# A change to a kernel

A Trainium2 kernel in raw Bass. Each change is traced through the code before it is run; then its result is given, and at the end why.

## The inputs

From the reference program:

~~~python
kernel_name = 'mk_prb_d2_jaxref_r4_e6f30c'
~~~

The reference program's inputs, by name, type and shape:

~~~text
L0_attn_x: float32 [8, 512, 256]
L0_attn_Wq: float32 [256, 1024]
L0_attn_bq: float32 [1024]
L0_attn_Wk: float32 [256, 1024]
L0_attn_bk: float32 [1024]
L0_attn_Wv: float32 [256, 1024]
L0_attn_bv: float32 [1024]
L0_attn_Wo: float32 [1024, 256]
L0_attn_bo: float32 [256]
L0_ffn_weight_int8: int8 [256, 256]
L0_ffn_weight_scale: float32 [256, 1]
L0_ffn_bias: float32 [256]
L1_attn_compare_left: float32 [256, 64]
L1_attn_compare_right: float32 [256, 64]
L1_attn_threshold: float32 [1]
L1_attn_gate_bias: float32 [1]
L1_ffn_W_r: float32 [256, 256]
L1_ffn_W_k: float32 [256, 256]
L1_ffn_W_v: float32 [256, 256]
L1_ffn_mu_r: float32 [256]
L1_ffn_mu_k: float32 [256]
~~~

## The kernel

This version passes the check below. Parts that the changes do not touch are left out, as marked.

~~~python
import concourse.bass as bass
from concourse import mybir
from contextlib import ExitStack
NB = 8
SQ = 512
D = 256
H = 16
L = 64
P = 128
NT = SQ // P
KT = D // P
NP = H // 2
NQ = NP // 2
NPH = 2 * NB * NQ
NR = NB * NP
AHEAD = 5
# ... lines 17 to 22 left out
G_Q, G_K, G_V, G_O, G_L, G_R, G_WR, G_WK, G_WV = range(9)
NG = 9
PAIR = {G_Q: slice(1, 3), G_K: slice(0, 4, 3)}
HL = L // 2
C_QK = 0
C_V = C_QK + KT * NP * D
C_O = C_V + KT * H * L
C_LR = C_O + NP * D
C_WR = C_LR + KT * 4 * L
C_WK = C_WR + KT * D
C_WV = C_WK + KT * D
C_END = C_WV + KT * D
V_BV, V_BO, V_FB, V_FS, V_MUR, V_MUK, V_END = 0, 8, 10, 12, 14, 16, 18
def build(nc, x_d, weights_d, w8_d, bqk_d, vec_d, thr_d, gate_d, tab_d, out_d):
# ... lines 37 to 45 left out
    with ctx:
        def sb(name, shape, dt):
            return ctx.enter_context(nc.sbuf_tensor(name, shape, dt))
        def sem(name):
            return ctx.enter_context(nc.semaphore(name))
        x_sb = sb("x_sb", [P, NB * NT, D], f32)
# ... lines 52 to 54 left out
        w8 = sb("w8", [P, KT, D], bf16)
# ... lines 56 to 65 left out
        fbow = sb("fbow", [P, D], f32)
        wsxw = sb("wsxw", [P, D], f32)
# ... lines 68 to 70 left out
        nbx = sb("nbx", [P, NB * NT], f32)
# ... lines 72 to 79 left out
        bvs = sb("bvs", [P, NP], f32)
# ... lines 81 to 90 left out
        arena = sb("arena", [P, ARENA], f32)
# ... lines 92 to 101 left out
        WST_AT = OTH_AT + NO * SQ + KT * SQ + KT * SQ // 2 + 2 * D
# ... lines 103 to 126 left out
        fft = carve(2 * D)
        wst_qk = pr_all[:, 0:C_V]
        tabraw = ptf_all[:, 0:2 * SQ].rearrange("p (a s) -> p a s", a=2)
        w8st = ptf_all[:, 2 * SQ:2 * SQ + 2 * KT * D].bitcast(i32)
        wst_v = oth_all[:, 0:C_O - C_V]
        wst_r = carve(C_LR - C_O)
        xn1 = [a[:, C_O - C_V:].rearrange("p (t d) -> p t d", t=NT) for a in (oth_all, otl_all)]
# ... lines 134 to 136 left out
        def columns(b):
# ... lines 138 to 141 left out
            return columns_of(oth_all[:, C_O - C_V:] if b == NB - 1 else xqf_all)
# ... lines 143 to 146 left out
        xn3 = carve(NT * D).rearrange("p (t d) -> p t d", t=NT)
        xn3h = [carve(NT * D, f16).rearrange("p (t d) -> p t d", t=NT) for _ in range(2)]
        xn3l = [carve(NT * D, f16).rearrange("p (t d) -> p t d", t=NT) for _ in range(2)]
# ... lines 150 to 169 left out
        y3 = carve(KT * SQ).rearrange("p (w s) -> p w s", w=2)
        carve = carver(WST_AT)
        kr = carve(KT * SQ).rearrange("p (k s) -> p k s", k=KT)
        kk = carve(KT * SQ).rearrange("p (k s) -> p k s", k=KT)
        st3 = sb("st3", [P, NT, 6], f32)
        mv3 = sb("mv3", [P, NB * NT, 2], f32)
        nw3 = sb("nw3", [P, 3, NB * NT], f32)
        nm3 = sb("nm3", [P, 2, NT], f32)
        x_loaded = [sem(f"x_loaded{b}") for b in range(NB)]
        wqk_loaded = sem("wqk_loaded")
        wv_loaded = sem("wv_loaded")
        wo_loaded = sem("wo_loaded")
        wr_loaded = sem("wr_loaded")
        tab_loaded = sem("tab_loaded")
        b_loaded = sem("b_loaded")
        c_loaded = sem("c_loaded")
        vec_loaded = sem("vec_loaded")
        stored = [sem(f"stored{u}") for u in range(2)]
# ... lines 188 to 193 stand in the diff
        xtl_done = sem("xtl_done")
        x_sent = [sem(f"x_sent{u}") for u in range(2)]
        x_in = [sem(f"x_in{u}") for u in range(2)]
        diag_done = sem("diag_done")
        rows_mm = sem("rows_mm")
        amax_done = sem("amax_done")
        wmax_done = sem("wmax_done")
        omax_done = sem("omax_done")
        ones_set = sem("ones_set")
        spread_out = sem("spread_out")
        spread_in = sem("spread_in")
        wt_mm = sem("wt_mm")
        gdiag_done = sem("gdiag_done")
        wall_done = sem("wall_done")
        dset = sem("dset")
        qk_hi = sem("qk_hi")
        qk_lo = sem("qk_lo")
        wv_hi = sem("wv_hi")
        wv_lo = sem("wv_lo")
# ... lines 213 to 216 left out
        w8_done = sem("w8_done")
# ... lines 218 to 306 left out
        wv_h = wh[:, C_V:C_O].rearrange("p (k n c) -> p k n c", k=KT, n=NP)
        wv_l = wl[:, C_V:C_O].rearrange("p (k n c) -> p k n c", k=KT, n=NP)
        wo_h = wh[:, C_O:C_LR].rearrange("p (n c) -> p n c", n=NP)
        wo_l = wl[:, C_O:C_LR].rearrange("p (n c) -> p n c", n=NP)
        lr_h = wh[:, C_LR:C_WR].rearrange("p (k a c) -> p k a c", k=KT, a=2)
        lr_l = wl[:, C_LR:C_WR].rearrange("p (k a c) -> p k a c", k=KT, a=2)
        def ffn_w(w, c):
            return w[:, c:c + KT * D].rearrange("p (k c) -> p k c", k=KT)
        def freed(n):
            if n < NO:
                return 0
            b, p = (n - NO) // NP, (n - NO) % NP
            return 16 * b + 8 + p + 1
        def staged(g):
            if g in (G_Q, G_K):
                return wst_qk.rearrange("p (a q c) -> p a q c", q=4, c=L)[:, :, PAIR[g], :]
            if g in (G_L, G_R):
                return wst_r[:, 0:C_WR - C_LR].rearrange("p (k a c) -> p k a c", k=KT, a=2)[:, :, g - G_L:g - G_L + 1, :]
            a = {G_V: wst_v, G_O: wst_r, G_WR: wst_r[:, C_WR - C_LR:C_WK - C_LR],
                 G_WK: wst_r[:, C_WK - C_LR:C_WV - C_LR], G_WV: wst_r[:, C_WV - C_LR:C_END - C_LR]}[g]
# ... lines 327 to 336 left out
        def wgroup(w, g):
            if g in (G_Q, G_K):
                return w[:, C_QK:C_V].rearrange("p (a q c) -> p a q c", q=4, c=L)[:, :, PAIR[g], :]
            if g in (G_L, G_R):
                return w[:, C_LR:C_WR].rearrange("p (k a c) -> p k a c", k=KT, a=2)[:, :, g - G_L:g - G_L + 1, :]
            a, b = {G_V: (C_V, C_O), G_O: (C_O, C_LR), G_WR: (C_WR, C_WK), G_WK: (C_WK, C_WV),
                    G_WV: (C_WV, C_END)}[g]
            return w[:, a:b].unsqueeze(1).unsqueeze(1)
        spread = wl[:, C_LR:C_LR + 2 * 5 * P].bitcast(f32)
        pj, wo, sx, sy, sz, pt0, pt1, ob = banks
        def two_rows(a):
            return a[:].unsqueeze(1).broadcast_to([P, 2, D])
        def o_bank(f):
            return wo if f < AHEAD else pj
        s_tile = {3: sx[:, 0:512], 0: sy[:, 0:128], 2: sy[:, 128:512], 1: sz[:, 0:256]}
        S_BANK = {1: 1, 0: 2, 2: 2, 3: 3}
        def made(per, n, k=0):
            return per * n + k + 1 if n >= 0 else 0
        def absent3(n):
            return not 0 <= n < NB
        @block.sync
        def _(sp):
            def load_rows(b):
                sp.dma_start(x_sb[:, b * NT:(b + 1) * NT, :], x_v[:, b * NT:(b + 1) * NT, :]).then_inc(x_loaded[b], 16)
            load_rows(0)
            sp.dma_start(vec[:], vec_d).then_inc(vec_loaded, 16)
            for k in range(KT):
                half = slice(k * C_V // KT, (k + 1) * C_V // KT)
                sp.dma_start(wst_qk[:, half], weights_d[:, half]).then_inc(wqk_loaded, 16)
            sp.dma_start(tabraw[:], tab_d).then_inc(tab_loaded, 16)
            b4 = bqk_d.rearrange("(q p c e r) -> r q p c e", q=NQ, p=2, c=4, e=2)
            for h in range(4):
                for a, c in ((0, 1 + h % 2), (1, 3 * (h % 2))):
# ... lines 370 to 385 stand in the diff
                sp.wait_ge(xth_done, KT * b + KT)
                sp.dma_start(xscr[b, 0], columns(b)[0]).then_inc(x_sent[b % 2], 16)
                sp.wait_ge(xtl_done, KT * b + KT)
                sp.dma_start(xscr[b, 1], columns(b)[1]).then_inc(x_sent[b % 2], 16)
            def fetch_columns(b):
                u = b % 2
                sp.wait_ge(x_sent[u], 32 * (NB // 2 - 1))
                sp.wait_ge(v_mm, NP * (b - 1))
                sp.wait_ge(xq_step, 3 * (b - 2) + 1)
                for c in range(2):
                    sp.dma_start(xs[u][c][:], xscr[b, c]).then_inc(x_in[u], 16)
            def move_queries(quad, par):
                f = 2 * quad
                after(sp, q_in[par], 64 * (quad // 2))
                for piece, tile, made_by, sent in ((0, hi_e, hie_done, hie_sent), (1, hi_o, hio_done, hio_sent),
                                                   (2, lo_e, loe_done, loe_sent), (3, lo_o, loo_done, loo_sent)):
                    sp.wait_ge(made_by, f + 1)
                    sp.dma_start(scr[par, 0, piece], tile).then_inc(sent, 16)
                after(sp, s_done, 12 * (quad - 1))
# ... lines 405 to 431 left out
            for quad in range(NB * NQ):
# ... lines 433 to 454 left out
                if quad == 7:
                    sp.wait_ge(wo_lo, 4)
                    sp.dma_start(wst_r, weights_d[:, C_LR:C_END]).then_inc(wr_loaded, 16)
            for b in range(NB):
                for u in range(2):
                    rows = slice(b * NT + 2 * u, b * NT + 2 * u + 2)
                    after(sp, o3_done, made(2, b, u))
                    sp.dma_start(out_v[:, rows, :], x_sb[:, rows, :]).then_inc(stored[u], 16)
# ... lines 463 to 465 left out
        def _(pool):
# ... lines 467 to 470 left out
            for m in (ident, identb):
                pool.affine_select(out=m[:], in_=m[:], compare_op=ALU.not_equal, fill=1.0, base=0,
                                   pattern=[[-1, P]], channel_multiplier=1).then_inc(consts, 1)
            pool.affine_select(out=maskb[:], in_=maskb[:], compare_op=ALU.is_ge, fill=MASKED, base=0,
# ... lines 475 to 479 left out
            for g, by, dsts in ((G_Q, L ** -0.5, (cosq, sinq)), (G_K, 1.0, (cosk, sink))):
# ... lines 481 to 514 left out
            def add_bias(b, h):
                if b == 0 and h == 0:
                    pool.wait_ge(fb_done, 1)
                tiles = x_sb[:, b * NT + 2 * h:b * NT + 2 * h + 2, :]
                pool.tensor_tensor(tiles, tiles, two_rows(fbow), ALU.add).then_inc(fb_done, 1)
            def add_ffn(b, h):
                pool.wait_ge(f_done, 2 * b + h + 1)
                pool.wait_ge(fb_done, 2 * b + h + 2)
                tiles = x_sb[:, b * NT + 2 * h:b * NT + 2 * h + 2, :]
                pool.tensor_tensor(tiles, tiles, fft.rearrange("p (t d) -> p t d", t=2), ALU.add).then_inc(fx_done, 1)
            def ring(n):
                b, r = n // NP - 1, n % NP
                normalise(n, 1, n % 2)
                rotate(n + AHEAD - 1)
                low_e(n + AHEAD - 1)
                low_o(n + AHEAD - 1)
# ... lines 531 to 533 left out
                if n == NP + 2:
                    add_ffn(0, 0)
                elif b >= 0 and r % 4 == 1 and n > NP + 1:
                    add_ffn(b, r // 4)
            for n in range(-AHEAD, NR):
# ... lines 539 to 558 left out
            def add_gated(n, w):
# ... lines 560 to 564 left out
                tiles = x_sb[:, n * NT + 2 * w:n * NT + 2 * w + 2, :]
                pool.tensor_tensor(tiles, tiles, y3[:, w].rearrange("p (t d) -> p t d", t=2), ALU.add).then_inc(yx_done, 1)
# ... lines 567 to 584 left out
                mix_before(n + 2, 2)
            pool.wait_ge(xf3_zero, 1)
            mix_before(0, 0)
            mix_before(0, 1)
            for h in range(2):
                add_ffn(NB - 1, h)
            mix_before(0, 2)
            for n in range(-1, NB):
                body3(n, n % 2)
        @block.scalar
        def _(act):
            act.wait_ge(consts, 6)
            act.activation(nm3[:, 0, 0:1], ident[:, 0:1], ACT.Exp)
            def columns_high(b, k):
                act.wait_ge(xt1_done, KT * b + k + 1)
                if 3 <= b < NB - 1:
                    act.wait_ge(x_sent[(b - 1) % 2], 32 * ((b - 1) // 2))
                if b == NB - 1:
                    act.wait_ge(amax_done, b)
# ... lines 604 to 621 stand in the diff
            for g in (G_Q, G_K):
# ... lines 623 to 632 stand in the diff
                    act.wait_ge(setup_done, 3)
                    for c in (2 * n - 12, 2 * n - 11):
                        part = slice(c * SQ, (c + 1) * SQ)
                        act.activation(wh[:, C_O:C_LR][:, part], wst_r[:, part], ACT.Copy, scale=inv[:, G_O:G_O + 1]).then_inc(wo_hi, 1)
                elif 24 <= n < 24 + NG - G_L:
                    act.wait_ge(setup_done, 4)
                    weights_high(G_L + n - 24, wr_hi)
            def high_e(f):
                if no_phase(f):
                    return
                act.wait_ge(r0_done, f + 1)
                after(act, hie_sent, 16 * f)
                act.activation(hi_e, r_e, ACT.Copy).then_inc(hie_done, 1)
            def high_o(f):
                if no_phase(f):
                    return
                act.wait_ge(r1_done, f + 1)
                after(act, hio_sent, 16 * f)
                act.activation(hi_o, r_o, ACT.Copy).then_inc(hio_done, 1)
            def v_whole(n):
# ... lines 653 to 655 left out
                act.activation(vf.rearrange("p t c -> p (t c)"), pj[:], ACT.Copy).then_inc(vf_done, 1)
            def exps(n, h, par, tiles):
# ... lines 658 to 660 left out
                for i in tiles:
                    act.wait_ge(max_done, 4 * (2 * n + h) + {1: 1, 0: 3, 2: 3, 3: 4}[i])
                    act.activation(pr[slot][:, OFF[i]:OFF[i + 1]], s_tile[i], ACT.Exp, bias=nm[:, slot, i:i + 1],
                                   accum_out=sm[:, slot, i:i + 1]).then_inc(exp_done, 1)
            def pt_whole(n, j, h=0):
# ... lines 666 to 668 left out
                act.activation(ptf[h][:, TOFF[j]:TOFF[j + 1]], (pt0, pt1)[h][:, 0:P * (NT - j)], ACT.Copy).then_inc(ptf_done[h], 1)
            def out_high(n):
# ... lines 671 to 674 left out
                if n == NP:
                    act.wait_ge(x_sent[1], 32 * (NB // 2 - 1))
                act.activation(oth[:, n % NO], ob[:], ACT.Identity, bias=bvs[:, n % NP:n % NP + 1]).then_inc(oth_done, 1)
            def ring(n):
# ... lines 679 to 683 left out
                high_e(n + AHEAD - 1)
# ... lines 685 to 687 left out
                high_o(n + AHEAD - 1)
                pt_whole(n, 1)
                exps(n + 1, 0, e, (3,))
                if 0 <= n < NB - 1:
                    normal_rows(n + 1, (0,))
# ... lines 693 to 696 left out
                if 0 <= n < NB - 1:
                    normal_rows(n + 1, (1,))
# ... lines 699 to 702 left out
                if 0 <= n < NB - 1:
                    normal_rows(n + 1, (2, 3))
            for n in range(-AHEAD, NR + 1):
                ring(n)
            def rows_high(n, par):
# ... lines 708 to 711 left out
                act.activation(xn3h[par], xn3, ACT.Copy).then_inc(xn3h_done, 1)
            def xt_high(n, k):
# ... lines 714 to 717 left out
                act.activation(xt3h[:, k, :], banks[2 + k][:], ACT.Copy).then_inc(xt3h_done, 1)
            def xt_whole(n, k):
# ... lines 720 to 722 left out
                act.activation(xf3[:, k, 1:SQ + 1], banks[2 + k][:], ACT.Copy).then_inc(xf3_done, 1)
            def side_high(n, s):
# ... lines 725 to 728 left out
                act.activation((ls3, rh3)[s], banks[2 + s][:], ACT.Copy).then_inc(lrh_done, 1)
            def exp3(n, i, par):
# ... lines 731 to 734 left out
                act.activation(pr3[:, par, i, :], banks[2 + i % 2][:], ACT.Exp, bias=nb3[:, par, i:i + 1], scale=sc_c[:, 0:1],
                               accum_out=sm3[:, par, i:i + 1]).then_inc(exp3_done, 1)
            def pt3_high(n, j):
# ... lines 738 to 741 left out
                act.activation(pt3h[:, j, :], banks[j % 2][:], ACT.Copy).then_inc(pt3h_done, 1)
            def mix_high(n, a):
# ... lines 744 to 747 left out
                act.activation(mixh[:, a, :], mix[:, a, :], ACT.Copy).then_inc(mixh_done, 1)
            def receptance_tanh(n, k, par):
# ... lines 750 to 753 left out
                act.activation(rg[par][:, k, :], banks[6 + k][:], ACT.Tanh, scale=sc_hr[:, 0:1]).then_inc(er_done, 1)
            def key_relu(n, k):
# ... lines 756 to 758 left out
                act.activation(kr[:, k, :], banks[6 + k][:], ACT.Relu, scale=sc[:, G_WK:G_WK + 1]).then_inc(kr_done, 1)
            def key_square(n, k):
# ... lines 761 to 764 left out
                act.activation(kk[:, k, :], kr[:, k, :], ACT.Square).then_inc(kk_done, 1)
            def key_high(n, k):
# ... lines 767 to 770 left out
                act.activation(kkh[:, k, :], kk[:, k, :], ACT.Copy).then_inc(kkh_done, 1)
# ... lines 772 to 802 left out
        def _(dve):
# ... lines 804 to 809 left out
            def root_guess(s, base, var, y0, t1):
                dve.tensor_scalar(t1, var, EPS, None, ALU.add).then_inc(s, 1)
                dve.wait_ge(s, base + 1)
                dve.tensor_scalar(y0.bitcast(u32), t1.bitcast(u32), 1, None, ALU.logical_shift_right).then_inc(s, 1)
                dve.wait_ge(s, base + 2)
                dve.tensor_scalar(y0.bitcast(i32), y0.bitcast(i32), -1.0, float(0x5F3759DF), ALU.mult, ALU.add).then_inc(s, 1)
                dve.wait_ge(s, base + 3)
            def root_step(s, base, r, y0, t1, t2):
                dve.tensor_tensor(t2, y0, y0, ALU.mult).then_inc(s, 1)
                dve.wait_ge(s, base + 4 + 3 * r)
                dve.scalar_tensor_tensor(out=t2, in0=t2, scalar=-0.5, in1=t1, op0=ALU.mult, op1=ALU.mult).then_inc(s, 1)
                dve.wait_ge(s, base + 5 + 3 * r)
                dve.scalar_tensor_tensor(out=y0, in0=t2, scalar=1.5, in1=y0, op0=ALU.add, op1=ALU.mult).then_inc(s, 1)
                dve.wait_ge(s, base + 6 + 3 * r)
            STAT_STEPS = 2 * NT
            ROOT_STEPS = 3 + 3 * NEWTON
            def statistics(tile, turn):
                base = STAT_STEPS * turn
                for c in range(NT):
                    dve.bn_stats(st3[:, c, :], x_sb[:, tile + c, :]).then_inc(st3_step, 1)
                for c in range(NT):
                    dve.wait_ge(st3_step, base + c + 1)
                    dve.sem_inc(dve_passed, 1)
                    dve.bn_aggr(mv3[:, tile + c, :], st3[:, c, :]).then_inc(st3_step, 1)
                dve.wait_ge(st3_step, base + STAT_STEPS)
            def roots(tiles, turn, parts=range(NEWTON + 1)):
                y0, t1, t2 = nw3[:, 0, tiles], nw3[:, 1, tiles], nw3[:, 2, tiles]
                for part in parts:
                    if part == 0:
                        root_guess(d1, turn * ROOT_STEPS, mv3[:, tiles, 1], y0, t1)
                    else:
                        root_step(d1, turn * ROOT_STEPS, part - 1, y0, t1, t2)
            def normal_rows(b, out, done, count):
                for c in range(NT):
                    last = dve.tensor_scalar(out[:, c, :], x_sb[:, b * NT + c, :],
                                             mv3[:, b * NT + c, 0:1], nw3[:, 0, b * NT + c:b * NT + c + 1],
                                             ALU.subtract, ALU.mult)
                last.then_inc(done, count)
            def row_sums(b):
                dve.wait_ge(x_loaded[b], 16)
                statistics(b * NT, b)
            def inverse_roots(batches, turn):
                tiles = slice(batches.start * NT, batches.stop * NT)
                roots(tiles, turn)
                dve.scalar_tensor_tensor(out=nbx[:, tiles], in0=mv3[:, tiles, 0], scalar=-1.0, in1=nw3[:, 0, tiles],
                                         op0=ALU.mult, op1=ALU.mult).then_inc(roots_done, 1)
            def row_maximum(b):
                dve.wait_ge(xn1_done, NT * (b + 1))
                dve.tensor_reduce(amax[:, b:b + 1], xn1[b % 2], AX.XY, ALU.max, apply_absolute_value=True).then_inc(amax_done, 1)
# ... lines 859 to 865 left out
            def over_partitions(count, turn):
                dve.wait_ge(wt_mm, turn + 1)
                link(dset, dve.tensor_reduce(gmax[0:count], ob[0:count, 0:P], AX.X, ALU.max))
                dve.tensor_scalar(gdiag[0:count, 0:count], ident[0:count, 0:count], gmax[0:count, 0:1], None,
                                  ALU.mult).then_inc(gdiag_done, 1)
# ... lines 871 to 886 left out
            def weights_low(g, hi, done):
                dve.wait_ge(*hi)
                dve.scalar_tensor_tensor(out=wgroup(wl, g), in0=staged(g), scalar=inv[:, g:g + 1], in1=wgroup(wh, g),
                                         op0=ALU.mult, op1=ALU.subtract).then_inc(done, 1)
            def pairs_low(g, e):
                for i, (src, (high, low)) in enumerate(halves(g)):
                    if i // 2 == e:
                        dve.wait_ge(qk_hi, 4 * (g - G_Q) + i + 1)
                        for head in range(2):
                            last = dve.scalar_tensor_tensor(out=low[:, :, head], in0=src[:, :, head], scalar=inv[:, g:g + 1],
                                                            in1=high[:, :, head], op0=ALU.mult, op1=ALU.subtract)
                last.then_inc(qk_lo, 1)
            def bias_rows():
                dve.wait_ge(consts, 6)
                dve.wait_ge(vec_loaded, 16)
                link(dset, dve.tensor_tensor(fbo[:], vec[:, V_BO:V_BO + KT], vec[:, V_FB:V_FB + KT], ALU.add))
                for k in range(KT):
                    dve.tensor_scalar(diag[:, k], ident[:], fbo[:, k:k + 1], None, ALU.mult)
                    last = dve.tensor_scalar(diag[:, KT + k], ident[:], vec[:, V_FS + k:V_FS + k + 1], None, ALU.mult)
                last.then_inc(diag_done, 1)
            dve.memset(ones[:], 1.0).then_inc(ones_set, 1)
# ... lines 908 to 915 stand in the diff
                columns_low(0, k)
            over_partitions(2, 0)
            weight_scale(slice(G_Q, G_V), 0)
            dve.wait_ge(b_loaded, 16 * 16)
            for g in (G_Q, G_K):
                dve.tensor_scalar(bcol[:, :, g - G_Q], bcol[:, :, g - G_Q], inv[:, g:g + 1], None, ALU.mult)
            pairs_low(G_Q, 0)
            pairs_low(G_Q, 1)
            def normalised(n):
                if absent3(n):
                    return
                after(dve, tr3_mm, made(2, n - 1, 1))
                after(dve, xn3l_done, made(1, n - 1))
                normal_rows(n, xn3, xn3_done, 1)
            def early(n):
                if n == NR - 2:
# ... lines 932 to 956 stand in the diff
                dve.scalar_tensor_tensor(out=wl[:, C_O:C_LR][:, part], in0=wst_r[:, part], scalar=inv[:, G_O:G_O + 1],
                                         in1=wh[:, C_O:C_LR][:, part], op0=ALU.mult, op1=ALU.subtract).then_inc(wo_lo, 1)
            def part_maximum(c):
                dve.wait_ge(wo_loaded, 16)
                dve.tensor_reduce(omax[:, c:c + 1], wst_r[:, c * SQ:(c + 1) * SQ], AX.X, ALU.max,
                                  apply_absolute_value=True).then_inc(omax_done, 1)
            def first_gap(n):
                if 0 <= n < NB:
                    row_maximum(n)
                if n == NB - 1:
                    dve.wait_ge(amax_done, NB)
                    dve.tensor_reduce(xmax1[:], amax[:], AX.X, ALU.max).then_inc(xm_done, 1)
                elif n == 8:
                    low_part(0)
                elif n == 9:
                    quantise(0, 1)
                elif n == 10:
                    low_part(2)
                elif n == 20:
                    column_maximum(slice(G_L, NG), 4)
# ... lines 977 to 983 stand in the diff
                    part_maximum(n + 1)
                elif n == 5:
                    column_maximum(slice(G_O, G_L), 2)
                    weight_scale(slice(G_O, G_L), 2)
                    dve.tensor_tensor(sc_vo[:], sc[:, G_V:G_V + 1], sc[:, G_O:G_O + 1], ALU.mult)
                elif n == 8:
                    low_part(1)
                elif n == 9:
                    quantise(0, 2)
                elif n == 10:
                    low_part(3)
                elif 13 <= n < 17:
                    if n == 13:
                        dve.wait_ge(wr_loaded, 16)
                        weight_maximum(slice(G_L, G_WR))
                    else:
                        weight_maximum(slice(G_WR + n - 14, G_WR + n - 13))
                elif n == 20:
                    weight_scale(slice(G_L, NG), 4)
                elif n == 21:
                    dve.scalar_tensor_tensor(out=sc_c[:], in0=sc[:, G_L:G_L + 1], scalar=D ** -0.5, in1=sc[:, G_R:G_R + 1],
                                             op0=ALU.mult, op1=ALU.mult)
                    dve.tensor_scalar(sc_hr[:], sc[:, G_WR:G_WR + 1], 0.5, None, ALU.mult)
                elif n == 22:
                    link(dset, dve.tensor_tensor(thr_c[:], inv[:, G_L:G_L + 1], inv[:, G_R:G_R + 1], ALU.mult))
                    dve.scalar_tensor_tensor(out=thr_c[:], in0=thr_c[:], scalar=D ** 0.5, in1=thr[:], op0=ALU.mult, op1=ALU.mult)
                elif n == 23:
                    dve.tensor_scalar(sc_hv[:], sc[:, G_WV:G_WV + 1], 0.5, None, ALU.mult)
                    dve.tensor_scalar(omu[:], vec[:, V_MUR:V_MUR + 4], -1.0, 1.0, ALU.mult, ALU.add)
# ... lines 1013 to 1019 stand in the diff
                elif n == 9:
                    quantise(0, 3)
            def input_scale():
                dve.wait_ge(spread_in, 16 * 2)
                link(dset, dve.tensor_reduce(xscale[:], spread[:, 0:P], AX.X, ALU.max))
                link(dset, dve.tensor_scalar(xscale[:], xscale[:], 1.0 / 127.0, EPS, ALU.mult, ALU.max))
                link(dset, dve.reciprocal(rscale[:], xscale[:]))
                dve.wait_ge(fb_done, 1)
                link(dset, dve.tensor_scalar(wsxw[:], wsxw[:], xscale[:, 0:1], None, ALU.mult))
            def even_terms(f):
                if no_phase(f):
                    return
                odd, quad = f % 2, f // 2 % NQ
                bias, (c, z) = bcol[:, quad, odd, 0:1], ((cosq, sinq), (cosk, sink))[odd]
                dve.wait_ge(e_mm, f + 1)
                if f < 2:
                    dve.wait_ge(tab_done, f + 1)
                after(dve, r0_done, f)
                dve.scalar_tensor_tensor(out=t_ec, in0=pj[:], scalar=bias, in1=c[:], op0=ALU.add, op1=ALU.mult)
                after(dve, r1_done, f)
                dve.scalar_tensor_tensor(out=t_es, in0=pj[:], scalar=bias, in1=z[:], op0=ALU.add, op1=ALU.mult).then_inc(te_done, 1)
            def odd_terms(f):
# ... lines 1042 to 1044 left out
                bias, (c, z) = bcol[:, quad, odd, 1:2], ((cosq, sinq), (cosk, sink))[odd]
                dve.wait_ge(o_mm, f + 1)
                src = o_bank(f)[:]
                dve.scalar_tensor_tensor(out=t_os, in0=src, scalar=bias, in1=z[:], op0=ALU.add, op1=ALU.mult)
                dve.scalar_tensor_tensor(out=t_oc, in0=src, scalar=bias, in1=c[:], op0=ALU.add, op1=ALU.mult).then_inc(to_done, 1)
            def maxima(n, h, par, tiles):
# ... lines 1051 to 1053 left out
                for i in tiles:
# ... lines 1055 to 1067 left out
            def out_low(n):
# ... lines 1069 to 1071 left out
                dve.scalar_tensor_tensor(out=otl[:, n % NO], in0=ob[:], scalar=bvs[:, n % NP:n % NP + 1], in1=oth[:, n % NO],
                                         op0=ALU.add, op1=ALU.subtract).then_inc(otl_done, 1)
            def quantise(b, step):
# ... lines 1075 to 1080 left out
                elif step == 1:
                    dve.wait_ge(xq_step, 3 * b + 1)
                    dve.tensor_scalar(xqf, xqf, rscale[:, 0:1], 127.0, ALU.mult, ALU.min).then_inc(xq_step, 1)
                elif step == 2:
                    dve.wait_ge(xq_step, 3 * b + 2)
                    dve.tensor_scalar(xqf, xqf, -128.0, MAGIC, ALU.max, ALU.add).then_inc(xq_step, 1)
                else:
                    dve.wait_ge(xq_step, 3 * b + 3)
                    if b == 0:
                        dve.wait_ge(x_sent[0], 32 * (NB // 2 - 1))
                    dve.tensor_scalar(xq, xqf, MAGIC, None, ALU.subtract).then_inc(xq_done, 1)
            def ffn_part(b, h, bank):
                dve.wait_ge(f_mm, 2 * b + h + 1)
                after(dve, fx_done, 2 * b + h)
                dve.tensor_tensor(fft.rearrange("p (t d) -> p t d", t=2), bank[:].rearrange("p (t d) -> p t d", t=2), two_rows(wsxw),
                                  ALU.mult).then_inc(f_done, 1)
            def residual(b, h, bank):
                dve.wait_ge(wo_mm, 16 * b + 8 * h + 8)
                dve.wait_ge(fx_done, 2 * b + h + 1)
                tiles = x_sb[:, b * NT + 2 * h:b * NT + 2 * h + 2, :]
                dve.scalar_tensor_tensor(out=tiles, in0=bank[:].rearrange("p (t d) -> p t d", t=2), scalar=sc_vo[:, 0:1], in1=tiles,
                                         op0=ALU.mult, op1=ALU.add).then_inc(x1_done, 1)
            def row_statistics(b):
                dve.wait_ge(x1_done, 2 * b + 2)
                statistics(b * NT, b + NB)
            def ring(n):
                b, r, e = n // NP, n % NP, (n + 1) % 2
                tail = b >= 1
                maxima(n + 1, 0, e, (1,))
                out_low(n - 1)
                first_gap(n)
                maxima(n + 1, 0, e, (0, 2))
                pt_whole(n, 0)
                if n == NP + 2 or tail and r % 4 == 0 and n > NP:
                    ffn_part(b - 1, r // 4, wo)
                maxima(n + 1, 0, e, (3,))
                if 1 <= n < NB:
                    columns_low(n, 0)
                pt_whole(n, 1)
                second_gap(n)
                even_terms(n + AHEAD)
                inverse(n + 1, 0, e)
                maxima(n + 1, 1, e, (1,))
                pt_whole(n, 2)
                maxima(n + 1, 1, e, (0, 2))
                if 1 <= n < NB:
                    columns_low(n, 1)
                maxima(n + 1, 1, e, (3,))
                pt_whole(n, 3)
                odd_terms(n + AHEAD)
                inverse(n + 1, 1, e)
                ring_end(n)
                if n >= NP and r >= NP - 4:
                    quantise(b, r - NP + 4)
# ... lines 1135 to 1139 left out
            for n in range(-AHEAD, NR):
# ... lines 1141 to 1155 left out
            def top(n, p, par):
# ... lines 1157 to 1161 left out
                two = slice(2 * p, 2 * p + 2)
# ... lines 1163 to 1194 left out
            def final(n, w, par):
# ... lines 1196 to 1199 left out
                for t in range(2):
                    i = 2 * w + t
                    tile = x_sb[:, n * NT + i, :]
                    last = dve.scalar_tensor_tensor(out=tile, in0=banks[4 + w][:, t * D:(t + 1) * D], scalar=rc3[:, par, i:i + 1],
# ... lines 1204 to 1248 left out
            roots(slice((NB - 2) * NT, NB * NT), 3)
# ... lines 1250 to 1252 left out
        def _(pe):
            pe.wait_ge(consts, 6)
            def columns_of_rows(b, k):
                pe.wait_ge(xn1_done, NT * (b + 1))
                after(pe, xtl_done, KT * (b - 1) + KT + k if b else 0)
                dst = banks[2 + k] if b == 0 else wo
                for c in range(NT):
                    last = pe.transpose(dst[:, c * P:(c + 1) * P], xn1[b % 2][:, c, k * P:(k + 1) * P], ident[:])
# ... lines 1261 to 1263 left out
            def weight_maxima(groups, turn):
                pe.wait_ge(wmax_done, groups.stop)
                maxima_across(wmax, groups, turn)
            def maxima_down(groups, turn):
                count = groups.stop - groups.start
                pe.wait_ge(gdiag_done, turn + 1)
                pe.matmul(ob[:, P:P + count], ones[0:count, :], gdiag[0:count, 0:count], start=True, stop=True).then_inc(wall_done, 1)
            def fill(count):
                for _ in range(count):
                    pe.matmul(sx[:, 0:P], identb[:], maskb[:], start=True, stop=True)
# ... lines 1274 to 1281 left out
            weight_maxima(slice(G_Q, G_V), 0)
            maxima_down(slice(G_Q, G_V), 0)
            fill(36)
# ... lines 1285 to 1304 left out
            def evens(f):
                if no_phase(f):
                    return
                after(pe, te_done if f < AHEAD else to_done, f)
                after(pe, vf_done, f - AHEAD + 1)
                quad_block(f, 0)
            def odds(f):
                if no_phase(f):
                    return
                if f < AHEAD:
# ... lines 1315 to 1318 left out
            def v(n):
                if absent(n):
                    return
                b, p = n // NP, n % NP
                hi, lo = xs[b % 2]
                if no_phase(n + AHEAD - 1):
                    after(pe, vf_done, n)
                else:
                    pe.wait_ge(to_done, n + AHEAD)
                if n == 0:
                    pe.wait_ge(wv_lo, 1)
# ... lines 1330 to 1336 left out
            def scores(n, h, tiles):
# ... lines 1338 to 1341 left out
                if h == 0 and tiles[0] == 1 and hh == 0:
                    pe.wait_ge(q_in[par], 64 * (n // 4 + 1))
                    pe.wait_ge(k_in[par], 96 * (n // 4 + 1))
                after(pe, exp_done, 4 * g - 4 + {1: 1, 0: 3, 3: 4}[tiles[0]])
                for i in tiles:
# ... lines 1347 to 1374 left out
            def attended(b, h, pairs, bank):
                for p in pairs:
                    if b == 0 and h == 0:
                        pe.wait_ge(wo_lo, p // 2 + 1)
                    slot = (NP * b + p) % NO
                    pe.wait_ge(otl_done, NP * b + p + 1)
                    if p == 0:
                        pe.wait_ge(f_done, 2 * b + h + 1)
                    for t in range(2):
                        rows = slice((2 * h + t) * P, (2 * h + t + 1) * P)
                        for a, (o, w) in enumerate(((oth, wo_h), (oth, wo_l), (otl, wo_h))):
                            last = pe.matmul(bank[:, t * D:(t + 1) * D], o[:, slot, rows], w[:, p, :],
                                             start=(p == 0 and a == 0 and t == 0), stop=(p == NP - 1 and a == 2 and t == 1),
                                             skip_group_check=True)
                    last.then_inc(wo_mm, 1)
            def ffn(b, h, bank):
                pe.wait_ge(xq_done, b + 1)
                after(pe, x1_done, 2 * b + (h if bank is wo else 0))
                if b == 0 and h == 0:
                    pe.wait_ge(w8_done, 1)
                    pe.wait_ge(xtl_done, KT * NB)
                for t in range(2):
# ... lines 1397 to 1402 stand in the diff
                v(n)
                pt(n, 0, 0, o)
                scores(n + 1, 0, (0, 2))
                if n == NP + 2:
                    ffn(0, 0, wo)
                elif n == NP + 3:
                    attended(0, 0, (3, 4), wo)
                elif n > NP + 1:
                    if r % 4 == 0:
                        ffn(b, r // 4, wo)
                    else:
                        attended(b, r // 4, (2 * (r % 4),), wo)
                if 1 <= n < NB:
                    columns_of_rows(n, 0)
                pt(n, 0, 1, o)
# ... lines 1418 to 1431 stand in the diff
                elif n == NP + 3:
                    attended(0, 0, (5, 6, 7), wo)
                elif n > NP + 1:
                    attended(b, r // 4, (0, 1) if r % 4 == 0 else (2 * (r % 4) + 1,), wo)
                if 1 <= n < NB:
                    columns_of_rows(n, 1)
                pt(n, 2, 0, o)
                pt(n, 2, 1, o)
                scores(n + 1, 1, (0, 2))
                pt(n, 3, 0, o)
# ... lines 1442 to 1447 stand in the diff
            def ffn3(w_at, hi, lo, c):
                wh_, wl_ = ffn_w(wh, w_at), ffn_w(wl, w_at)
                cols = slice(c * P, (c + 1) * P)
                return [q for k in range(KT) for q in ((wh_[:, k, cols], hi(k)), (wh_[:, k, cols], lo(k)),
                                                       (wl_[:, k, cols], hi(k)))]
            def bank_free(users):
                for s, per, n, k in users:
                    if not absent3(n):
                        after(pe, s, made(per, n, k))
                        return
            def turn(n, k, *users):
                if absent3(n):
                    return
                after(pe, xn3_done, made(1, n))
                bank_free(users)
                for c in range(NT):
                    last = pe.transpose(banks[2 + k][:, c * P:(c + 1) * P], xn3[:, c, k * P:(k + 1) * P], ident[:])
                last.then_inc(tr3_mm, 1)
            def sides(n, s, *users):
# ... lines 1467 to 1482 left out
            def rows_product(bank, w, parts, inc):
                for t in range(2):
                    rows = slice((2 * w + t) * P, (2 * w + t + 1) * P)
                    for a, (lhs, rhs) in enumerate(parts):
                        last = pe.matmul(bank[:, t * D:(t + 1) * D], lhs[:, rows], rhs, start=(t == 0 and a == 0),
# ... lines 1488 to 1520 left out
            def av3(n, j, par):
# ... lines 1522 to 1527 left out
                for a, (pp, vv) in enumerate(((pt3h, xn3h[par]), (pt3h, xn3l[par]), (pt3l, xn3h[par]))):
                    for t in range(NT):
                        last = pe.matmul(banks[4 + t // 2][:, t % 2 * D:(t % 2 + 1) * D], pp[:, j, t * P:(t + 1) * P], vv[:, j],
# ... lines 1531 to 1582 left out
def kernel(**inputs):
# ... lines 1584 to 1589 left out
    def paired(q, k):
        q, k = (np.swapaxes(w.reshape(-1, NP, 2, L // 2, 2), -1, -2).reshape(-1, NP, 2, L) for w in (q, k))
        return np.stack([k[:, :, 0], q[:, :, 0], q[:, :, 1], k[:, :, 1]], axis=2).reshape(-1, NP * 4 * L)
# ... lines 1593 to 1601 left out
    arrays = {
        "x": a["L0_attn_x"].reshape(NB * SQ, D), "weights": weights, "w8": w8, "bqk": bqk, "vec": vec,
# ... lines 1604 to 1608 left out
    out = nc.dram_tensor("out", (NB * SQ, D), mybir.dt.float32, kind="ExternalOutput").ap()
    build(nc, *args, out)
    r = run_bass_kernel_spmd(nc, [{"in_" + k: v for k, v in arrays.items()}], core_ids=[0])
    return r.results[0]["out"].reshape(NB, SQ, D)
~~~

## The check

Each version is built for the chip and then run in the instruction-level simulator with its race detector on. The run must end, and the outputs must be finite and agree with the reference within bounds. A version can fail by a data race, a semaphore race, a deadlock, NaN or inf, wrong values, a read of memory that it has not written, or a refusal by the build. The simulator fills memory that was never written with NaN and refuses most reads of bytes that still belong to an earlier tile. The race detector takes semaphore waits and drains, with what follows from them, as order. Queue order serves between TensorE's matmuls and transposes, except in the row-tile case below; on another engine it does not order a compute instruction's write after an earlier compute instruction's read, whatever the distance. It also counts as data races, when nothing orders them, two engines on one PSUM bank and 32-partition quadrant, reads included; two matmuls from different row tiles of one tiling mode into one bank and quadrant; and two Pool instructions in which different Q7 cores both read or both write the same 16 partitions, the cores being counted from each operand's start partition. A wait on an engine's compute instruction covers its earlier compute instructions. Most reads of SBUF or PSUM bytes last written under another tensor's name are refused, padding included.

## Change 1, to the kernel above

~~~diff
--- before.py
+++ after.py
@@ -188,6 +188,8 @@
         consts = sem("consts")
         d1 = sem("d1")
         roots_done = sem("roots_done")
+        act_step = sem("act_step")
+        act_stats = sem("act_stats")
         xn1_done = sem("xn1_done")
         xt1_done = sem("xt1_done")
         xth_done = sem("xth_done")
@@ -370,16 +372,15 @@
                     for e in range(2):
                         sp.dma_start(bcol[h * HL:(h + 1) * HL, :, a, e], b4[:, :, h // 2, c, e],
                                      allow_slow_non_contiguous=True).then_inc(b_loaded, 16)
+            load_rows(3)
+            load_rows(4)
             sp.dma_start(wst_v, weights_d[:, C_V:C_O]).then_inc(wv_loaded, 16)
-            load_rows(1)
-            load_rows(2)
+            for b in (1, 5, 2, 6, 7):
+                load_rows(b)
             sp.dma_start(w8st, w8_d.bitcast(i32)).then_inc(c_loaded, 16)
-            load_rows(3)
             sp.dma_start(wst_r, weights_d[:, C_O:C_LR]).then_inc(wo_loaded, 16)
             sp.dma_start(thr[:], thr_d.partition_broadcast(P)).then_inc(c_loaded, 16)
             sp.dma_start(gate[:], gate_d.partition_broadcast(P)).then_inc(c_loaded, 16)
-            for b in range(4, NB):
-                load_rows(b)
             def store_columns(b):
                 if not 2 <= b < NB:
                     return
@@ -604,18 +605,34 @@
                 src = banks[2 + k] if b == 0 else wo
                 act.activation(columns(b)[0][:, k], src[:], ACT.Copy).then_inc(xth_done, 1)
             def normal_rows(b, tiles):
-                act.wait_ge(roots_done, 2)
+                act.wait_ge(roots_done, 2 if b > 0 else 1)
                 after(act, amax_done, b - 1)
                 after(act, xt1_done, KT * (b - 1))
                 for c in tiles:
                     t = b * NT + c
                     act.activation(xn1[b % 2][:, c, :], x_sb[:, t, :], ACT.Identity, bias=nbx[:, t:t + 1],
                                    scale=nw3[:, 0, t:t + 1]).then_inc(xn1_done, 1)
+            def row_sums(b):
+                tiles, base = range(b * NT, b * NT + NT), (2 * NT + 2) * (b - 3)
+                all_tiles = slice(b * NT, b * NT + NT)
+                act.wait_ge(x_loaded[b], 16)
+                for t in tiles:
+                    act.activation(xn1[1][:, t % NT, :], x_sb[:, t, :], ACT.Identity, accum_out=nw3[:, 1, t:t + 1]).then_inc(act_step, 1)
+                act.wait_ge(act_step, base + NT)
+                act.activation(nbx[:, all_tiles], nw3[:, 1, all_tiles], ACT.Copy, scale=-1.0 / D).then_inc(act_step, 1)
+                act.wait_ge(act_step, base + NT + 1)
+                for t in tiles:
+                    act.activation(xn1[1][:, t % NT, :], x_sb[:, t, :], ACT.Square, bias=nbx[:, t:t + 1],
+                                   accum_out=nw3[:, 2, t:t + 1]).then_inc(act_step, 1)
+                act.wait_ge(act_step, base + 2 * NT + 1)
+                act.activation(mv3[:, all_tiles, 0], nw3[:, 1, all_tiles], ACT.Copy, scale=1.0 / D).then_inc(act_step, 1)
+                act.activation(mv3[:, all_tiles, 1], nw3[:, 2, all_tiles], ACT.Copy, scale=1.0 / D).then_inc(act_stats, 1)
             def weights_high(g, done):
                 act.activation(wgroup(wh, g), staged(g), ACT.Copy, scale=inv[:, g:g + 1]).then_inc(done, 1)
             act.wait_ge(rows_mm, 1)
             act.activation(fbow[:], ob[:, 0:D], ACT.Copy)
             act.activation(wsxw[:], ob[:, D:2 * D], ACT.Copy).then_inc(fb_done, 1)
+            normal_rows(0, range(NT))
             for k in range(KT):
                 columns_high(0, k)
             act.wait_ge(setup_done, 1)
@@ -623,10 +640,16 @@
                 for src, (high, low) in halves(g):
                     act.activation(high, src, ACT.Copy, scale=inv[:, g:g + 1]).then_inc(qk_hi, 1)
             def later_weights(n):
-                if n == 1 - AHEAD:
+                if n == -AHEAD:
+                    row_sums(3)
+                    row_sums(4)
+                elif -AHEAD < n < 3 - AHEAD:
+                    row_sums(n + AHEAD + 4)
+                elif n == NP:
                     act.wait_ge(c_loaded, 16 * 3)
                     act.activation(w8[:], w8st.rearrange("p (k c w) -> p k c w", k=KT, w=2)[:, :, :, 0], ACT.Copy).then_inc(w8_done, 1)
                 elif n == 3 - AHEAD:
+                    row_sums(7)
                     act.wait_ge(setup_done, 2)
                     weights_high(G_V, wv_hi)
                 elif n in (6, 7):
@@ -908,8 +931,6 @@
             bias_rows()
             row_sums(0)
             inverse_roots(slice(0, 1), 0)
-            dve.wait_ge(roots_done, 1)
-            normal_rows(0, xn1[0], xn1_done, NT)
             dve.wait_ge(wqk_loaded, 32)
             weight_maximum(slice(G_Q, G_V))
             for k in range(KT):
@@ -932,25 +953,18 @@
                     dve.wait_ge(r1_done, NPH)
                     normalised(0)
                 elif n == -AHEAD:
+                    pairs_low(G_K, 0)
+                    pairs_low(G_K, 1)
+                elif n == 1 - AHEAD:
                     dve.wait_ge(wv_loaded, 16)
                     weight_maximum(slice(G_V, G_O))
                     row_sums(1)
-                    pairs_low(G_K, 0)
-                    pairs_low(G_K, 1)
-                elif n == 1 - AHEAD:
+                elif n == 2 - AHEAD:
+                    over_partitions(1, 1)
                     row_sums(2)
-                    row_sums(3)
-                    over_partitions(1, 1)
-                elif n == 2 - AHEAD:
-                    row_sums(4)
-                    row_sums(5)
+                elif n == 3 - AHEAD:
                     weight_scale(slice(G_V, G_O), 1)
                     dve.tensor_scalar(bvs[:], vec[:, V_BV:V_BV + NP], inv[:, G_V:G_V + 1], None, ALU.mult)
-                elif n == 3 - AHEAD:
-                    row_sums(6)
-                    row_sums(7)
-                    weights_low(G_V, (wv_hi, 1), wv_lo)
-                    inverse_roots(slice(1, NB), 1)
             def low_part(c):
                 part = slice(c * SQ, (c + 1) * SQ)
                 dve.wait_ge(wo_hi, c + 1)
@@ -977,7 +991,9 @@
                 elif 25 <= n < 25 + NG - G_L:
                     weights_low(G_L + n - 25, (wr_hi, n - 24), wr_lo)
             def second_gap(n):
-                if n == 0:
+                if n == -1:
+                    weights_low(G_V, (wv_hi, 1), wv_lo)
+                elif n == 0:
                     part_maximum(0)
                     part_maximum(1)
                 elif n == 1 or n == 2:
@@ -1013,7 +1029,10 @@
                 elif NR - 6 <= n <= NR - 3:
                     roots(slice(0, (NB - 2) * NT), 2, (n - (NR - 6),))
             def ring_end(n):
-                if n == 7:
+                if n == -1:
+                    dve.wait_ge(act_stats, NB - 3)
+                    inverse_roots(slice(1, NB), 1)
+                elif n == 7:
                     quantise(0, 0)
                 elif n == 8:
                     input_scale()
@@ -1397,6 +1416,7 @@
                     rows = slice((2 * h + t) * P, (2 * h + t + 1) * P)
                     product(bank[:, t * D:(t + 1) * D], [(xq[:, k, rows], w8[:, k, :]) for k in range(KT)],
                             f_mm if t == 1 else None)
+            FILL = (0, 60, 0, 50)
             def ring(n):
                 b, r, o, e = n // NP - 1, n % NP, n % 2, (n + 1) % 2
                 scores(n + 1, 0, (1,))
@@ -1418,14 +1438,9 @@
                 scores(n + 1, 0, (3,))
                 pt(n, 1, 0, o)
                 pt(n, 1, 1, o)
-                if n == 1 - AHEAD:
-                    fill(120)
+                if -AHEAD < n < -1:
+                    fill(FILL[n + AHEAD])
                 evens(n + AHEAD)
-                if n == 1 - AHEAD:
-                    weight_maxima(slice(G_V, G_O), 1)
-                if n == 2 - AHEAD:
-                    fill(60)
-                    maxima_down(slice(G_V, G_O), 1)
                 scores(n + 1, 1, (1,))
                 if n == NP + 2:
                     attended(0, 0, (0, 1, 2), wo)
@@ -1442,6 +1457,11 @@
                 scores(n + 1, 1, (3,))
                 pt(n, 3, 1, o)
                 odds(n + AHEAD)
+                if n == 2 - AHEAD:
+                    weight_maxima(slice(G_V, G_O), 1)
+                elif n == 3 - AHEAD:
+                    maxima_down(slice(G_V, G_O), 1)
+                    fill(30)
                 av(n)
             for n in range(-AHEAD, NR):
                 ring(n)
~~~

### Trace

**Step 1. Hunks in order.**
- Semaphores `act_step` and `act_stats` are added.
- SP loads are reordered: batches 3, 4, `wst_v`, then 1, 5, 2, 6, 7, then `w8st`, `wst_r`, `thr`, `gate`.
- ACT `normal_rows` waits `roots_done` 1 for batch 0. A new ACT `row_sums` touches `xn1[1]`, `nw3[:, 1]`, `nw3[:, 2]`, `nbx`, `mv3`. `normal_rows(0, ...)` moves to ACT.
- `later_weights`: `row_sums(3..7)` is added, and the `w8` conversion moves from ring `1 - AHEAD` = -4 to ring `NP` = 8.
- DVE set-up drops its `normal_rows(0)`. `early` keeps only `row_sums(1)` and `row_sums(2)`.
- `weights_low(G_V)` moves to `second_gap(-1)`, and `inverse_roots(slice(1, NB), 1)` to `ring_end(-1)`.
- PE: fills are rescheduled, and `weight_maxima` and `maxima_down` move to the ends of rings -3 and -2. Banks `ob` and `sx`.

**Step 2. ACT `row_sums` counts.** Does `base` match? Each call increments `act_step` NT + 1 + NT + 1 = 10 times, and `base` is `(2 * NT + 2) * (b - 3)`, which is 0, 10, ..., 40. For b=3 the waits are 4, 5 and 9; for b=5 they are 24, 25 and 29; for b=7 they are 44, 45 and 49. Calls run 3, 4, 5, 6, 7 on one engine, so the counts agree. The `Square` pass rewrites `xn1[1]` after `act.wait_ge(act_step, base + NT + 1)`, which covers the Identity writes. The next call's Identity follows the `base + 2 * NT + 1` wait. `nbx` is written before `Square` reads it, behind the same wait of 5. These closures come from explicit semaphores, not ACT queue order.

**Step 3. Hand-over to DVE.** `act_stats` rises once per batch: two at ring -5, one each at -4, -3 and -2, so 5 = NB - 3. DVE waits `act_stats` 5 at ring -1 before `roots` overwrites `nw3[:, 1]` and `nw3[:, 2]` and before `nbx` is rewritten. ACT reads the results after `roots_done` 2. For batch 0, `roots_done` 1 comes from the `nbx` instruction, behind the root steps. The four `xn1_done` increments still total NT. `nw3` columns 0..3 and 12..31 are disjoint while both engines work. The operands (SBUF fp32, pointer bias, accumulator output) are ordinary ACTIVATE forms; the Trainium skill's ScalarE page lists scale, bias and an accumulator output. This closes.

**Step 4. Set-up chain for G_V.** Is there a cycle? DVE ring -4 gives `wmax_done` 3. PE at the end of ring -3 runs `weight_maxima`, and DVE at `early(-3)` waits `wt_mm` 2 for it. PE's `evens(2)` before it needs `te_done` 2, made by DVE rings -5 and -4. The waits of `odds(2)` are left out; the natural need is `to_done` 2, also from those rings. `maxima_down` at PE ring -2 needs `gdiag_done` 2, from `over_partitions(1, 1)`. DVE `weight_scale` at -2 then lets ACT run `weights_high(G_V)`, DVE runs `weights_low` at -1, and PE `v(0)` waits `wv_lo` 1. No cycle appears in the printed lines. `FILL` indices for n = -4, -3, -2 are 1, 2, 3, within four entries. The fills into `sx` and the scores at ring -1 are both TensorE.

**Step 5. The moved `w8` read.** Who else owns the bytes of `w8st`? `w8st = ptf_all[:, 2 * SQ:2 * SQ + 2 * KT * D]` covers fp32 columns 1024 to 2047 of `ptf_all`. `pt_whole` writes `ptf[h][:, TOFF[j]:TOFF[j+1]]`, with lengths `P * (NT - j)`: 512, 384, 256, 128, so 1280 per head and 2560 for two heads. The definition of `ptf` is left out; its name and the set-up staging say it is cut from `ptf_all`. Then head 0 ends in 1152..1279 and head 1 takes 1280..2559, so both meet `w8st`.

Before the change, `act.wait_ge(c_loaded, 16 * 3)` stood at ACT ring -4, ahead of every `ptf` write. Now it stands at ring 8, while `pt_whole(0, j)` runs on DVE and ACT from ring 0.

Does another wait order the `w8st` DMA before those writes? DVE's `part_maximum` at ring 0 waits `wo_loaded`, a later DMA of the same queue. The Trainium skill's DMA page states that completion is not FIFO per issuing engine, so that wait says nothing about the `w8st` transfer. The `x_loaded` and `wv_loaded` waits cover transfers issued earlier. No printed line waits on `c_loaded` before ring 8. The DMA write of `w8st` and the ring-0 writes of `ptf` are therefore unordered, a write-write race between a DMA queue and DVE or ACT. Even if the timing were kind, ring 8 would convert attention weights instead of `w8`, which would be wrong values at `ffn`.

**Step 6. The removed DVE `row_sums`: which waits go with it?** `statistics(tile, turn)` uses `base = STAT_STEPS * turn` with STAT_STEPS = 8, and each call adds 8 to `st3_step`. Formerly turns 0..7 brought the count to 64, and `row_statistics(0)` calls `statistics(0, 0 + NB)` with base 64. Now only turns 0, 1 and 2 run, leaving 24. `row_statistics(0)` adds four from `bn_stats`, reaching 28, then waits `st3_step` for 65. ACT increments `act_step`, never `st3_step`. The diff leaves both functions alone. The call to `row_statistics` is left out, but the second normalisation needs it. DVE would stand there for ever. It needs `x1_done` 2, reached only after `attended` completes all pairs of batch 0's two halves, so past ring 8.

**Step 7. Remaining places.** The ACT `elif n == NP` branch does not shadow `n in (6, 7)`. DVE's own `normal_rows` remains in use by `normalised`. `quantise(0, 1)` and its neighbours are untouched. The SP order delays no load that an earlier wait depends on in a circle.

**Step 8. Weighing.** Two faults stand. The hang at `st3_step` 65 follows wholly from printed counts, but lies past ring 8. The lost `c_loaded` order over the `w8st` bytes is met at ring 0, and on every schedule, because no printed wait supplies the order; it rests on `ptf` lying in `ptf_all`, whose line is not printed. With the race detector on, the forecast is a data race between the `w8st` load and the first `ptf` writes, with the DVE hang as the next most likely report.

Verdict before the run: it fails with a data race (chance of passing: 2 in 100).

### Result

The version failed with a data race.

~~~text
RaceCondition: Single-core race (core 0)
READ(arena) without proper synchronization with prior op WRITE(arena) which is Activation instruction #277, but this READ is only synchronized with Activation instructions through #273.
Prior Instruction I-3919 : ACT Activation wait:S[pt_done0]>=36 out=[dt.float32@arena_set+17024:[[28672, 128], [1, 128]]] in=[dt.float32@bank5_set:[[512, 128], [1, 128]], 0, 1, 0] func=ActivationFunctionType.Copy  update:S[ptf_done0]++1
Current Instruction I-3923 : ACT Activation wait:S[c_loaded]>=48 out=[dt.bfloat16@w8_set:[[512, 128], [1, 512]]] in=[dt.int32@arena_set+16896:[[28672, 128], [2, 512]], 0, 1, 0] func=ActivationFunctionType.Copy  update:S[w8_done]++1
~~~

## Trying a fix

Step 5 found this fault. ACT instruction I-3919, waiting `pt_done0` 36, writes head 0's last 128 `ptf` columns at 17024. I-3923 then converts `w8st` from 16896, so ring 8 reads bytes already reused. Step 6 found the second count, `st3_step`.

~~~diff
--- before.py
+++ after.py
@@ -646,9 +646,8 @@
                 elif -AHEAD < n < 3 - AHEAD:
                     row_sums(n + AHEAD + 4)
-                elif n == NP:
+                elif n == 3 - AHEAD:
+                    row_sums(7)
                     act.wait_ge(c_loaded, 16 * 3)
                     act.activation(w8[:], w8st.rearrange("p (k c w) -> p k c w", k=KT, w=2)[:, :, :, 0], ACT.Copy).then_inc(w8_done, 1)
-                elif n == 3 - AHEAD:
-                    row_sums(7)
                     act.wait_ge(setup_done, 2)
                     weights_high(G_V, wv_hi)
@@ -1122,5 +1121,5 @@
             def row_statistics(b):
                 dve.wait_ge(x1_done, 2 * b + 2)
-                statistics(b * NT, b + NB)
+                statistics(b * NT, b + 3)
             def ring(n):
                 b, r, e = n // NP, n % NP, (n + 1) % 2
~~~

The conversion now precedes `weights_high` at ring -2, and DVE's `wv_hi` wait at ring -1 covers it before any `ptf` write at ring 0. The `c_loaded` wait depends only on unconditional loads. Three DVE calls leave `st3_step` at 24, which is the new base of turn 3. The remaining risk is a left-out line that counts `st3_step` or `dve_passed`, or a fault after ring 8; passing is the likelier outcome. Chance of passing: 77 in 100.

The patched version passed the check.

The run confirms the patched version in the check; it was not run on a chip. The patch cures the lost bytes, but gives up the conversion at ring `NP` and puts `weights_high(G_V, wv_hi)` behind `c_loaded` 48. The `wv_hi` wait is DVE's; it reaches ACT's own `ptf` writes by a chain. DVE then makes `wv_lo`, PE waits for it in `v(0)`, ahead of `pt(0, ...)`, and ACT's writes follow through `pt_done`. The `pt_done` waits stand in left-out lines; the message shows one, on I-3919. The `b + 3` hunk was not tested alone.

## Why change 1 failed

The rule is one of lifetime: staged bytes must be read before their next owner writes them, and those writes must be ordered after the read. A semaphore in front of the late read would order it but bring back nothing, since the bytes are no longer `w8`.

Before the change the conversion sat at `n == 1 - AHEAD`, ahead of `weights_high(G_V, wv_hi)`, and DVE's wait on `wv_hi` came before its ring-0 writes.

A chip would be harmed as well: by the code, FFN weights, at least those under head 0's columns, would be attention data.

The trace in hindsight. The forecast was right. Step 5 decided it: it found the move of the conversion and the overlap, and said ring 8 "would convert attention weights instead of `w8`". It rested on the unprinted layout of `ptf`, which the reported offsets bear out for head 0.

The pair it ranked first was not the one reported. Steps 5 and 8 blame "a write-write race between a DMA queue and DVE or ACT", "met at ring 0, and on every schedule"; the run went through ring 0 without that report, and the pair named is an ACT write and an ACT read. Why the DMA pair was not reported is not shown. Step 5's "that wait says nothing about the `w8st` transfer" is too strong: the Trainium skill's DMA page says that each engine's semaphore increment lands only after that engine's earlier writes, so the full count of a later DMA of the same queue covers an earlier one on every engine that both use. It is a later DMA on fewer engines that leaves the others open.

Step 6's hang (28 against 65) was never run by itself. The patched version lacks it: `b + 3` gives base 24 for batch 0.

To carry over. When a conversion of staged data is moved later, check which buffer shares the staging bytes and when that buffer is first written; the read must stay ahead of it, with a wait that the first writes follow, those on the reading engine included. Where calls to a counting helper are removed, recount the base of its later calls.
